# A change to a kernel

A Trainium2 kernel in raw Bass. Each change is traced through the code before it is run; then its result is given, and at the end why.

## The inputs

The reference program's inputs, by name, type and shape:

~~~text
x: float32 [2, 256, 128]
ctx_1024: float32 [2, 512, 128]
g_xattn: float32 [1]
g_ffn: float32 [1]
L0_xattn_Wq1: float32 [128, 512]
L0_xattn_Wk1: float32 [128, 512]
L0_xattn_Wv1: float32 [128, 512]
L0_xattn_Wk2: float32 [128, 512]
L0_xattn_Wv2: float32 [128, 512]
L0_xattn_Wo: float32 [512, 128]
L0_xattn_bo: float32 [128]
L0_ffn_gate_w: float32 [128, 8]
L0_ffn_gate_b: float32 [8]
L0_ffn_w1: float32 [8, 128, 512]
L0_ffn_b1: float32 [8, 512]
L0_ffn_w2: float32 [8, 512, 128]
L0_ffn_b2: float32 [8, 128]
L0_ffn_ws1: float32 [128, 512]
L0_ffn_bs1: float32 [512]
L0_ffn_ws2: float32 [512, 128]
L0_ffn_bs2: float32 [128]
~~~

## The kernel

This version passes the check below. Parts that the changes do not touch are left out, as marked.

~~~python
from contextlib import ExitStack
from math import log
from struct import pack, unpack
import concourse.bass as bass
from concourse import mybir
F32 = mybir.dt.float32
F16 = mybir.dt.float16
ALU = mybir.AluOpType
ACT = mybir.ActivationFunctionType
AX_X = mybir.AxisListType.X
P = 128
B = 2
T1 = 256
T2 = 512
D = 128
HEADS = 8
DH = 64
INNER = HEADS * DH
PAIRS = HEADS // 2
KEYS = T1 + T2
KT = KEYS // P
QT = T1 // P
NT = B * QT
NH = B * HEADS
E = 8
NE = E + 1
HID = 512
HC = HID // P
NW = 6
WK2, WK1, WQ, WV2, WV1, WO = range(NW)
RING = 4
EORDER = [E] + list(range(E))
EPS = 1e-5
S_ACTV = 64.0
S_W = 1024.0
S_SCORE = S_ACTV * S_ACTV
SHIFT_ROW = S_SCORE
SHIFT_PAIR, = unpack("<f", pack("<ee", SHIFT_ROW, SHIFT_ROW))
P_SCALE = S_ACTV
SHIFT_P = log(P_SCALE) * DH ** 0.5
NONE = -3.0e38
PICKED = 3.0e38
ST_LAG = 2
HI_LAG = 3
PV_LAG = 4
FFN0 = NH + ST_LAG
NF = B * NE
STEPS = FFN0 + NF + 4
TAIL0 = [HEADS + PV_LAG, NH + PV_LAG + 1]
BIAS_STEP = 10
EARLY = 3
FSPLIT0 = 15
TAIL_O0, TAIL_O1, TAIL_WO, TAIL_X, TAIL_GATE, TAIL_COMB, TAIL_B2 = TAIL_STAGES = (0, 1, 2, 4, 5, 7, 8)
def late_items(i, q):
    if i >= len(LATE_PLAN):
        return range(0)
    counts = [c for step in LATE_PLAN for c in step]
    n = NI - LATE + sum(counts[:2 * i + q])
    return range(n, n + counts[2 * i + q])
def place(h):
    return h % 2 * PAIRS + h // 2
def tail_of(i):
    return [(b, i - TAIL0[b]) for b in range(B) if i - TAIL0[b] in TAIL_STAGES]
def plan_items():
    items = [("tc", 0), ("tx", 0)]
    for p in range(PAIRS):
        items += [("k", 0, p), ("q", p)]
    items += [("v", 0, 0), ("tc", 1)]
    items += [("v", 0, t) for t in range(1, KT)]
    items += [("v", 1, t) for t in range(KT - LAST_V)]
    items += [("k", 1, p) for p in range(PAIRS)]
    items += [("v", 1, t) for t in range(KT - LAST_V, KT)]
    return items
LAST_V = 2
ITEMS = plan_items()
NI = len(ITEMS)
WARM_START, WARM_LAYERNORM, WARM_STEP = 14, 9, 8
LATE_PLAN = [(2, 2), (2, 1), (0, 1), (0, 1)]
LATE_SLOT = [1, 2, 3, 1, 2, 1, 2, 3, 3]
LATE = len(LATE_SLOT)
SLOT = [(n - (NI - LATE)) % 4 for n in range(NI - LATE)] + LATE_SLOT
def before(n, slot):
    return max([m + 1 for m in range(n) if SLOT[m] == slot], default=0)
SPLIT_BEFORE = {1: [WK2, WK1], 2: [WQ], 5: [WV2], 8: [WV1], 10: [WO]}
SPLIT_ORDER = [w for n in sorted(SPLIT_BEFORE) for w in SPLIT_BEFORE[n]]
BY_POOL = [WV2, WO]
SPLIT_AT = {w: sum(1 for v in SPLIT_ORDER[:SPLIT_ORDER.index(w) + 1] if v not in BY_POOL) for w in SPLIT_ORDER}
GROUPS = [[(0, 1), (1, PAIRS)], [(0, 2), (2, PAIRS)]]
def group_of(b, p):
    return max(p0 for p0, _ in GROUPS[b] if p0 <= p)
LO_LAST = NH - 1
def lo_tiles(j):
    return 3 if j < LO_LAST else 0
def pool_lo(j, g):
    return 2 * j + g + 1 - max(0, j - LO_LAST + (g == 1)) if j >= 0 else 0
HB = 3
SHARED_LO = range(NF - 1, NF)
def shared(k):
    return sum(1 for m in SHARED_LO if m < k)
def hi_count(k):
    return k + shared(k)
def hid_parts(k):
    return [(0, HC // 2), (HC // 2, HC)] if k in SHARED_LO else [(0, HC)]
def shifts_before(n):
    return sum(1 for u, m in MISC.items() if m < n and u[0] == "shift")
def plan_misc():
    uses = []
    for i in range(STEPS):
        if 1 <= i <= NH:
            uses.append(("shift", i - 1))
        if i == BIAS_STEP:
            uses.append(("b1", 0))
        for b, s in tail_of(i):
            uses.append((s, b))
    return {u: n for n, u in enumerate(uses)}
MISC = plan_misc()
def block_kernel(nc, x, ctx_in, g_xattn, g_ffn, Wq1, Wk1, Wv1, Wk2, Wv2, Wo, bo,
                 gate_w, gate_b, w1, b1, w2, b2, ws1, bs1, ws2, bs2, out):
    stack = ExitStack()
    with stack:
        def sb(name, shape, dt):
            return stack.enter_context(nc.sbuf_tensor(name, shape, dt))
        def sem(name):
            return stack.enter_context(nc.semaphore(name))
# ... lines 125 to 128 left out
        prob_two = prob_all[:, 2 * 3 * T1:].rearrange("p (a t n) -> p a t n", a=2, t=3)
        def prob(j, g):
            return (prob_one, prob_two)[g][:, j % 2]
        xT = sb("xT", [P, 2, B * T1], F16)
        cT = sb("cT", [P, 2, B * T2], F16)
        ring = sb("ring", [P, RING, 2, 512], F32)
        wa = sb("wa", [P, 2, NW, 512], F16)
        wf = sb("wf", [P, 2, NE, 2, 512], F16)
        kab = sb("kab", [P, 2, HEADS, KEYS], F16)
        k_a = kab[:, 0]
        k_b = kab[:, 1]
        kflat = kab[:, :, :, :].rearrange("p a h n -> p (a h n)")
        hid = kflat[:, 0:4096].bitcast(F32).rearrange("p (u n) -> p u n", u=2)
        hid_hi = kflat[:, 4096:7168].rearrange("p (u n) -> p u n", u=HB)
        hid_lo = kflat[:, 7168:10240].rearrange("p (u n) -> p u n", u=HB)
        k_nat = sb("k_nat", [P, 2, PAIRS, KEYS], F16)
        qab = sb("qab", [P, 2, HEADS, B * T1], F16)
        q_a = qab[:, 0]
        q_b = qab[:, 1]
        qo = sb("qo", [P, 2, 4, 512], F16)
        q_nat = qo
        oT = qo
        v_hi = sb("v_hi", [P, B * KT, HEADS, DH + 1], F16)
        v_lo = sb("v_lo", [P, B * KT, HEADS, DH], F16)
        p_hi = sb("p_hi", [P, 3, KT, T1], F16)
# ... lines 154 to 156 left out
        acc = sb("acc", [P, NT, D], F32)
# ... lines 158 to 176 left out
        c_sw = sb("c_sw", [P, 1], F32)
# ... lines 178 to 184 left out
        gdiff = sb("gdiff", [P, NT], F32)
        gexp = sb("gexp", [P, NT], F32)
        gsum = sb("gsum", [P, NT], F32)
        gtop = sb("gtop", [P, NT, 2], F32)
        comb = sb("comb", [P, NT, NE], F32)
        comb_s = sb("comb_s", [P, NT, NE], F32)
        combT = cT[0:NE, 0, :].bitcast(F32)
        banks = stack.enter_context(nc.psum_tensor("banks", [P, 8, 512], F32))
        def span(first, n):
            return banks[:, first:first + 2, :].rearrange("p a n -> p (a n)")[:, 0:n]
        o_ps = banks[:, 6, 0:QT * (DH + 1)].rearrange("p (q d) -> p q d", q=QT)
        misc = banks[:, 7, :]
        ld_x, ld_small, ld_rows = sem("ld_x"), sem("ld_small"), sem("ld_rows")
        ld_ctx = [sem(f"ld_ctx{b}") for b in range(B)]
        wp_hi, wp_scaled, wp_lo = sem("wp_hi"), sem("wp_scaled"), sem("wp_lo")
        ld_w = [sem(f"ld_w{w}") for w in range(NW)]
        ld_f = [sem(f"ld_f{j}") for j in range(NE)]
        zeros_ready = sem("zeros_ready")
        consts = sem("consts")
        pool_chain = sem("pool_chain")
        dve_chain = sem("dve_chain")
        var_ready = sem("var_ready")
        rstd_ready = sem("rstd_ready")
        xn_ready = sem("xn_ready")
        tanh_done = sem("tanh_done")
# ... lines 210 to 219 left out
        exp_done = sem("exp_done")
        ph_act = sem("ph_act")
        pl_done = sem("pl_done")
        pd_done = sem("pd_done")
        pv_ps = sem("pv_ps")
        o_done = sem("o_done")
        misc_ps = sem("misc_ps")
        misc_hi = sem("misc_hi")
        misc_done = sem("misc_done")
        gexp_go, gexp_done = sem("gexp_go"), sem("gexp_done")
        comb_ready = sem("comb_ready")
        e_scaled, e_hi, e_lo = sem("e_scaled"), sem("e_hi"), sem("e_lo")
        f_hi, f_lo = sem("f_hi"), sem("f_lo")
        h_ps = sem("h_ps")
        gelu_done = sem("gelu_done")
        hh_done, hl_done = sem("hh_done"), sem("hl_done")
        hd_done = sem("hd_done")
        y_ps = sem("y_ps")
        y_done = sem("y_done")
        stored = sem("stored")
        x_d = x.rearrange("b (t p) d -> p (b t) d", p=P)
        ctx_d = ctx_in.rearrange("b (t p) d -> b p t d", p=P)
        out_d = out.rearrange("b (t p) d -> b p t d", p=P)
        w_d = {WK2: Wk2, WK1: Wk1, WQ: Wq1, WV2: Wv2, WV1: Wv1}
        def ring_a(w):
            n = SPLIT_ORDER.index(w)
            return ring[:, n // 2, n % 2, :]
        def ring_f(j):
            return ring[:, (3 + j) % RING]
        def wait_split(engine, w):
            if w in BY_POOL:
                engine.wait_ge(wp_lo, BY_POOL.index(w) + 1)
            else:
                engine.wait_ge(w_lo, SPLIT_AT[w])
        def ctx_cols(b, t):
            return slice(b * T2 + t * P, b * T2 + (t + 1) * P)
        def item_out(n):
            kind = ITEMS[n][0]
            return span(2 * SLOT[n], KEYS if kind == "k" else 512)
        block = stack.enter_context(nc.Block())
        @block.sync
        def _(sp):
            def load_a(w):
                dst = ring_a(w)
                if w == WO:
                    sp.dma_start(dst.rearrange("p (c n) -> p c n", n=D),
                                 Wo.rearrange("(c p) n -> p c n", p=P)).then_inc(ld_w[w], 16)
                else:
                    sp.dma_start(dst, w_d[w]).then_inc(ld_w[w], 16)
            def load_f(j):
# ... lines 270 to 277 left out
                elif j >= RING + EARLY:
                    sp.wait_ge(f_lo, j - RING - EARLY + 1)
                sp.dma_start(slot[:, 0, :], src1).then_inc(ld_f[j], 16)
                sp.dma_start(slot[:, 1, :].rearrange("p (c n) -> p c n", n=D),
# ... lines 282 to 292 left out
            def stack_k(b, p0, p1):
                done = k_st[b * PAIRS + p0]
                n = p1 - p0
                sp.wait_ge(item_lo, ITEMS.index(("k", b, p1 - 1)) + 1)
                if b > 0:
                    sp.wait_ge(score_ps, 2 * 2 * p1)
                for half in range(2):
                    src = slice(DH * half, DH * half + DH)
                    heads = slice(place(2 * p0 + half), place(2 * p1 + half - 2) + 1)
                    sp.dma_start(kab[0:DH, :, heads, :],
                                 k_nat[src, 0:1, p0:p1, :].broadcast_to([DH, 2, p1 - p0, KEYS])).then_inc(done, 16)
                    sp.dma_start(kab[DH:P, 0, heads, :], k_nat[src, 1, p0:p1, :]).then_inc(done, 16)
            def stack_q(p0, p1):
                done = q_st[p0]
                sp.wait_ge(item_lo, ITEMS.index(("q", p1 - 1)) + 1)
                for half in range(2):
                    src = slice(DH * half, DH * half + DH)
                    heads = slice(place(2 * p0 + half), place(2 * p1 + half - 2) + 1)
                    sp.dma_start(qab[0:DH, :, heads, :], q_nat[src, :, p0:p1, :]).then_inc(done, 16)
                    sp.dma_start(qab[DH:P, 0, heads, :], q_nat[src, 0, p0:p1, :]).then_inc(done, 16)
# ... lines 313 to 329 left out
            for b in range(B):
                sp.wait_ge(y_done, QT * NE * (b + 1))
                sp.dma_start(out_d[b], acc[:, QT * b:QT * b + QT, :]).then_inc(stored, 16)
            sp.wait_ge(stored, 16 * B)
        @block.gpsimd
        def _(pool):
            n = 0
            def link(ins):
                nonlocal n
                n += 1
                ins.then_inc(pool_chain, 1)
                pool.wait_ge(pool_chain, n)
            nc.gpsimd.memset(c_mhalf[:, :], -0.5).then_inc(consts, 1)
            link(nc.gpsimd.memset(ident[:, :], 0.0))
            nc.gpsimd.affine_select(out=ident[:, :], in_=ident[:, :], compare_op=ALU.not_equal, fill=1.0,
                                    base=0, pattern=[[-1, P]], channel_multiplier=1).then_inc(consts, 1)
            pool.wait_ge(consts, 2)
            nc.gpsimd.memset(k_b[DH:DH + 1, :, :].bitcast(F32), SHIFT_PAIR).then_inc(consts, 1)
            pool.wait_ge(consts, 3)
            pool.wait_ge(var_ready, 1)
            nc.gpsimd.tensor_tensor(rstd[:, 0:NT], vare[:, 0:NT], c_mhalf[:, 0:NT], ALU.pow).then_inc(rstd_ready, 1)
            pool.wait_ge(rstd_ready, 1)
            nc.gpsimd.memset(v_hi[:, :, :, DH:DH + 1], S_ACTV).then_inc(consts, 1)
            link(nc.gpsimd.memset(c_sw[:, :], S_W))
            link(nc.gpsimd.memset(c_e[:, :], 2.718281828459045))
            nc.gpsimd.memset(logit[:, :, :], NONE).then_inc(consts, 1)
            nc.gpsimd.memset(pick8[:, :, :], NONE).then_inc(consts, 1)
            nc.gpsimd.memset(comb[:, :, :], 1.0).then_inc(consts, 1)
            def split_early(j):
                pool.wait_ge(ld_f[j], 32)
                src = ring_f(j).rearrange("p a n -> p (a n)")
                hi = wf[:, 0, EORDER[j], :, :].rearrange("p a n -> p (a n)")
                s_w = c_sw[:, :].broadcast_to([P, 2 * 512])
                nc.gpsimd.tensor_tensor(hi, src, s_w, ALU.mult).then_inc(e_hi, 1)
                pool.wait_ge(e_hi, j + 1)
                nc.gpsimd.tensor_tensor(src, src, s_w, ALU.mult).then_inc(e_scaled, 1)
                pool.wait_ge(e_scaled, j + 1)
                nc.gpsimd.tensor_tensor(wf[:, 1, EORDER[j], :, :].rearrange("p a n -> p (a n)"), src, hi,
                                        ALU.subtract).then_inc(e_lo, 1)
            def split_by_pool(w):
                n = BY_POOL.index(w)
                s_w = c_sw[:, :].broadcast_to([P, 512])
                pool.wait_ge(ld_w[w], 16)
                nc.gpsimd.tensor_tensor(wa[:, 0, w, :], ring_a(w), s_w, ALU.mult).then_inc(wp_hi, 1)
                pool.wait_ge(wp_hi, n + 1)
                nc.gpsimd.tensor_tensor(ring_a(w), ring_a(w), s_w, ALU.mult).then_inc(wp_scaled, 1)
                pool.wait_ge(wp_scaled, n + 1)
                nc.gpsimd.tensor_tensor(wa[:, 1, w, :], ring_a(w), wa[:, 0, w, :], ALU.subtract).then_inc(wp_lo, 1)
            split_by_pool(WV2)
            split_early(0)
            pool.wait_ge(tanh_done, 1)
            pool.wait_ge(ld_small, 48)
            link(nc.gpsimd.tensor_scalar(bo_sb[:, :], bo_sb[:, :], gates[:, 2:3], None, ALU.mult))
            pool.wait_ge(xn_ready, NT)
            for t in range(NT):
                nc.gpsimd.tensor_tensor(x_sb[:, t, :], x_sb[:, t, :], bo_sb[:, :], ALU.add).then_inc(xb_done, 1)
            def prob_lo(j, g):
                pool.wait_ge(ph_act, 2 * j + g + 1)
                n = lo_tiles(j) if g else 3
                dst = slice(3 * g, 3 * g + n)
                nc.gpsimd.tensor_tensor(p_lo[:, j % 3, dst, :], prob(j, g)[:, 0:n, :], p_hi[:, j % 3, dst, :],
                                        ALU.subtract).then_inc(pl_done, 1)
            for j in range(1, EARLY):
                if j == EARLY - 1:
                    split_by_pool(WO)
                split_early(j)
            for i in range(STEPS):
                if 0 <= i - HI_LAG < NH:
                    prob_lo(i - HI_LAG, 0)
                    if lo_tiles(i - HI_LAG) > 0:
                        prob_lo(i - HI_LAG, 1)
                for b, s in tail_of(i - 1):
                    if s == TAIL_WO:
                        t = NT + QT * b
                        pool.wait_ge(var_ready, 2 + b)
                        nc.gpsimd.tensor_tensor(rstd[:, t:t + QT], vare[:, t:t + QT], c_mhalf[:, t:t + QT],
                                                ALU.pow).then_inc(rstd_ready, 1)
                    if s == TAIL_GATE:
                        pool.wait_ge(gexp_go, b + 1)
                        nc.gpsimd.tensor_tensor(gexp[:, QT * b:QT * b + QT], c_e[:, :],
                                                gdiff[:, QT * b:QT * b + QT], ALU.pow).then_inc(gexp_done, 1)
                k = i - FFN0 - 1
                if 0 <= k < NF:
                    pool.wait_ge(hh_done, hi_count(k) + 1)
                    c0, c1 = hid_parts(k)[0]
                    cols = slice(c0 * T1, c1 * T1)
                    nc.gpsimd.tensor_tensor(hid_lo[:, k % HB, cols], hid[:, k % 2, cols], hid_hi[:, k % HB, cols],
                                            ALU.subtract).then_inc(hl_done, 1)
        @block.scalar
        def _(act):
            def split_a(w):
                act.wait_ge(ld_w[w], 16)
                nc.scalar.activation(wa[:, 0, w, :], ring_a(w), ACT.Copy, scale=S_W).then_inc(w_hi, 1)
            def tanh_gates():
                act.wait_ge(ld_small, 48)
                nc.scalar.activation(gates[:, 2:4], gates[:, 0:2], ACT.Tanh).then_inc(tanh_done, 1)
            def item_of(n):
                item = ITEMS[n]
                for w in SPLIT_BEFORE.get(n, []):
                    if w not in BY_POOL:
                        split_a(w)
                if n == 8:
                    tanh_gates()
                act.wait_ge(item_ps, n + 1)
                src = item_out(n)
                kind = item[0]
# ... lines 436 to 439 left out
                elif kind == "k":
                    _, b, p = item
                    if b > 0:
                        act.wait_ge(k_st[group_of(0, p)], 64)
                    dst, s = k_nat[:, 0, p, :], 1.0 / S_W
                elif kind == "q":
                    dst, s = q_nat[:, 0, item[1], :], 1.0 / S_W
                else:
                    _, b, t = item
                    dst, s = v_hi[:, b * KT + t, :, 0:DH], 1.0 / S_W
                    src = src.rearrange("p (h d) -> p h d", d=DH)
                nc.scalar.activation(dst, src, ACT.Copy, scale=s).then_inc(item_hi, 1)
            for n in range(NI - LATE):
                item_of(n)
            def exp_half(j, g):
                act.wait_ge(score_ps, 2 * j + g + 1)
                if j >= 2:
                    act.wait_ge(pl_done, pool_lo(j - 2, g))
                nc.scalar.activation(prob(j, g), span(2 + 2 * g, 3 * T1).rearrange("p (t n) -> p t n", t=3), ACT.Exp,
                                     scale=DH ** -0.5 / S_SCORE).then_inc(exp_done, 1)
            def make_hi(j, g):
                act.wait_ge(exp_done, 2 * j + g + 1)
                if j >= 3:
                    act.wait_ge(pv_ps, QT * (j - 2))
                nc.scalar.activation(p_hi[:, j % 3, 3 * g:3 * g + 3, :], prob(j, g), ACT.Copy).then_inc(ph_act, 1)
            for i in range(STEPS):
                for n in late_items(i, 0):
# ... lines 467 to 470 left out
                for b, s in tail_of(i - 1):
                    if s in (TAIL_O0, TAIL_O1):
                        act.wait_ge(misc_ps, MISC[(s, b)] + 1)
                        t = QT * b + s
                        nc.scalar.activation(oT[:, 0, t, :], misc, ACT.Copy, scale=S_ACTV).then_inc(misc_hi, 1)
                    if s == TAIL_X:
                        act.wait_ge(misc_ps, MISC[(s, b)] + 1)
                        nc.scalar.activation(x2h[:, 0, b * T1:(b + 1) * T1], misc[:, 0:T1], ACT.Copy,
                                             scale=S_ACTV).then_inc(misc_hi, 1)
                j = i - ST_LAG
                if 0 <= j < NH:
                    exp_half(j, 0)
                    make_hi(j, 0)
                if i >= ST_LAG:
                    for n in late_items(i, 1):
                        item_of(n)
                if 0 <= j < NH:
                    exp_half(j, 1)
                    make_hi(j, 1)
                k = i - FFN0
                if 0 <= k < NF:
                    e = EORDER[k % NE]
                    if k >= 2:
                        act.wait_ge(hl_done, k - 1)
                        if shared(k - 1) > 0:
                            act.wait_ge(hd_done, shared(k - 1))
                    for c in range(HC):
                        act.wait_ge(h_ps, HC // 2 * k + c // 2 + 1)
                        nc.scalar.activation(hid[:, k % 2, c * T1:(c + 1) * T1],
                                             span(2 * (k % 2), HC * T1)[:, c * T1:(c + 1) * T1], ACT.Gelu,
                                             bias=b1T[:, e * HC + c:e * HC + c + 1],
                                             scale=1.0 / (S_ACTV * S_W)).then_inc(gelu_done, 1)
                j = i - FSPLIT0
                if EARLY <= j < NE:
                    act.wait_ge(ld_f[j], 32)
                    nc.scalar.activation(wf[:, 0, EORDER[j], :, :], ring_f(j), ACT.Copy, scale=S_W).then_inc(f_hi, 1)
        @block.vector
        def _(dve):
            n_chain = 0
            n_mhi = 0
            def mark(ins):
                nonlocal n_chain
                n_chain += 1
                ins.then_inc(dve_chain, 1)
            def settle():
                dve.wait_ge(dve_chain, n_chain)
            def link(ins):
                mark(ins)
                settle()
            def row_statistics(src, first, tiles):
                for t in range(tiles):
                    mark(nc.vector.bn_stats(stats[:, first + t, :], src[:, t, :]))
                settle()
                for t in range(tiles):
                    mark(nc.vector.bn_aggr(mv[:, first + t, :], stats[:, first + t, :]))
                settle()
                nc.vector.tensor_scalar(vare[:, first:first + tiles], mv[:, first:first + tiles, 1], EPS, None,
                                        ALU.add).then_inc(var_ready, 1)
            def normalise_rows(src, first, tiles, phase):
                dve.wait_ge(rstd_ready, phase)
                for t in range(tiles):
                    nc.vector.tensor_scalar(xn[:, (first + t) % NT, :], src[:, t, :], mv[:, first + t, 0:1],
                                            rstd[:, first + t:first + t + 1], ALU.subtract,
                                            ALU.mult).then_inc(xn_ready, 1)
            def split_a(w):
                dve.wait_ge(w_hi, SPLIT_AT[w])
                nc.vector.scalar_tensor_tensor(out=wa[:, 1, w, :], in0=ring_a(w), scalar=S_W, in1=wa[:, 0, w, :],
                                               op0=ALU.mult, op1=ALU.subtract).then_inc(w_lo, 1)
            def item_of(n):
                item = ITEMS[n]
                if item[0] == "tx":
                    normalise_rows(x_sb, 0, NT, 1)
                for w in SPLIT_BEFORE.get(n, []):
                    if w not in BY_POOL:
                        split_a(w)
                dve.wait_ge(item_hi, n + 1)
                src = item_out(n)
                kind = item[0]
# ... lines 549 to 563 left out
                nc.vector.scalar_tensor_tensor(out=dst, in0=src, scalar=s, in1=hi, op0=ALU.mult,
                                               op1=ALU.subtract).then_inc(item_lo, 1)
            nc.vector.memset(zeros[:, :], 0.0).then_inc(zeros_ready, 1)
            dve.wait_ge(ld_x, 16)
            row_statistics(x_sb, 0, NT)
            for n in range(NI - LATE):
                item_of(n)
            dve.wait_ge(tanh_done, 1)
            mark(nc.vector.tensor_scalar(scales[:, 0:1], gates[:, 2:3], 1.0 / (S_ACTV * S_W), None, ALU.mult))
            mark(nc.vector.tensor_scalar(scales[:, 1:2], gates[:, 3:4], 1.0 / S_W, None, ALU.mult))
            def take_max(i, q):
                dve.wait_ge(max_ps, QT * i + q + 1)
                nc.vector.tensor_reduce(nmax[:, i, q:q + 1], span(0, KEYS), AX_X, ALU.max,
                                        negate=True).then_inc(max_done, 1)
            def reciprocals(j):
                dve.wait_ge(pv_ps, QT * (j + 1))
                mark(nc.vector.reciprocal(rsum[:, j, :], o_ps[:, :, DH]))
            def normalise(j):
                b, h = divmod(j, HEADS)
                settle()
                nc.vector.tensor_tensor(o_sb[:, QT * b:QT * b + QT, h * DH:(h + 1) * DH], o_ps[:, :, 0:DH],
                                        rsum[:, j, :].unsqueeze(2).broadcast_to([P, QT, DH]),
                                        ALU.mult).then_inc(o_done, 1)
            def lo_of_misc(dst, hi, n):
                nc.vector.scalar_tensor_tensor(out=dst, in0=misc[:, 0:n], scalar=S_ACTV, in1=hi, op0=ALU.mult,
                                               op1=ALU.subtract).then_inc(misc_done, 1)
            def tail_first(b, s):
# ... lines 591 to 593 left out
                if s == TAIL_COMB:
# ... lines 595 to 604 left out
                    nc.vector.tensor_scalar(comb_s[:, tiles, :], comb[:, tiles, :], scales[:, 1:2], None,
                                            ALU.mult).then_inc(comb_ready, 1)
                    dve.wait_ge(comb_ready, b + 1)
            def tail(b, s):
                nonlocal n_mhi
                tiles = slice(QT * b, QT * b + QT)
                cols = slice(b * T1, (b + 1) * T1)
                dve.wait_ge(misc_ps, MISC[(s, b)] + 1)
                if s in (TAIL_O0, TAIL_O1, TAIL_X):
                    n_mhi += 1
                    dve.wait_ge(misc_hi, n_mhi)
                if s in (TAIL_O0, TAIL_O1):
                    t = QT * b + s
                    lo_of_misc(oT[:, 1, t, :], oT[:, 0, t, :], INNER)
                elif s == TAIL_WO:
                    dve.wait_ge(xb_done, NT)
                    nc.vector.scalar_tensor_tensor(
                        out=acc[:, tiles, :].rearrange("p t d -> p (t d)"), in0=misc[:, 0:QT * D],
                        scalar=scales[:, 0:1], in1=x_sb[:, tiles, :].rearrange("p t d -> p (t d)"),
                        op0=ALU.mult, op1=ALU.add).then_inc(misc_done, 1)
                    dve.wait_ge(misc_done, MISC[(s, b)] + 1 - shifts_before(MISC[(s, b)]))
                    row_statistics(acc[:, tiles, :], NT + QT * b, QT)
                elif s == TAIL_X:
                    link(nc.vector.tensor_copy(x2T[:, cols], misc[:, 0:T1]))
                    lo_of_misc(x2h[:, 1, cols], x2h[:, 0, cols], T1)
                elif s == TAIL_GATE:
                    nc.vector.tensor_tensor(logit[:, tiles, 0:E], misc[:, 0:QT * E].rearrange("p (t e) -> p t e", e=E),
                                            gb[:, :].unsqueeze(1).broadcast_to([P, QT, E]),
                                            ALU.add).then_inc(misc_done, 1)
                    dve.wait_ge(misc_done, MISC[(s, b)] + 1 - shifts_before(MISC[(s, b)]))
                    for t in range(QT * b, QT * b + QT):
                        mark(nc.vector.max(top8[:, t, :], logit[:, t, 0:E]))
                    settle()
                    mark(nc.vector.tensor_copy(pick8[:, tiles, 0:2], top8[:, tiles, 0:2]))
                    nc.vector.tensor_tensor(gdiff[:, tiles], top8[:, tiles, 1], top8[:, tiles, 0],
                                            ALU.subtract).then_inc(gexp_go, 1)
                    mark(nc.vector.tensor_tensor(first[:, tiles, :], logit[:, tiles, 0:E],
                                                 top8[:, tiles, 0:1].broadcast_to([P, QT, E]), ALU.is_equal))
# ... lines 643 to 648 left out
                elif s == TAIL_COMB:
                    nc.vector.tensor_copy(combT[:, cols], misc[0:NE, 0:T1]).then_inc(misc_done, 1)
                elif s == TAIL_B2:
                    nc.vector.scalar_tensor_tensor(
                        out=acc[:, tiles, :].rearrange("p t d -> p (t d)"), in0=misc[:, 0:QT * D],
                        scalar=gates[:, 3:4], in1=acc[:, tiles, :].rearrange("p t d -> p (t d)"),
                        op0=ALU.mult, op1=ALU.add).then_inc(misc_done, 1)
                    dve.wait_ge(misc_done, MISC[(s, b)] + 1 - shifts_before(MISC[(s, b)]))
            def shift_out(j):
                dve.wait_ge(misc_ps, MISC[("shift", j)] + 1)
                b, h = divmod(j, HEADS)
                nc.vector.tensor_scalar(q_b[DH:DH + 1, place(h), b * T1:(b + 1) * T1], misc[0:1, 0:T1],
                                        1.0 / SHIFT_ROW, SHIFT_P, ALU.mult, ALU.add).then_inc(shift_done, 1)
            def last_lo(j):
                dve.wait_ge(ph_act, 2 * j + 2)
                n = lo_tiles(j)
                nc.vector.tensor_tensor(p_lo[:, j % 3, 3 + n:6, :], prob(j, 1)[:, n:, :], p_hi[:, j % 3, 3 + n:6, :],
                                        ALU.subtract).then_inc(pd_done, 1)
            for i in range(STEPS):
                k = i - FFN0 - 1
                if 0 <= k < NF:
                    if k >= HB:
                        dve.wait_ge(y_ps, k - HB + 1)
                    for c0, c1 in hid_parts(k):
                        dve.wait_ge(gelu_done, HC * k + c1)
                        cols = slice(c0 * T1, c1 * T1)
                        nc.vector.tensor_copy(hid_hi[:, k % HB, cols], hid[:, k % 2, cols]).then_inc(hh_done, 1)
                    if k in SHARED_LO:
                        dve.wait_ge(hh_done, hi_count(k + 1))
                        nc.vector.tensor_tensor(hid_lo[:, k % HB, cols], hid[:, k % 2, cols],
                                                hid_hi[:, k % HB, cols], ALU.subtract).then_inc(hd_done, 1)
                if i < NH:
                    take_max(i, 0)
                for n in late_items(i, 0):
                    item_of(n)
                for b, s in tail_of(i - 1):
                    tail(b, s)
                for b, s in tail_of(i):
                    tail_first(b, s)
                if i < NH:
                    take_max(i, 1)
                if 1 <= i <= NH:
                    shift_out(i - 1)
# ... lines 692 to 695 left out
                if 0 <= i - PV_LAG < NH:
                    normalise(i - PV_LAG)
                for n in late_items(i, 1):
                    item_of(n)
                k = i - FFN0 - 3
                if 0 <= k < NF:
                    b, e = k // NE, EORDER[k % NE]
                    dve.wait_ge(y_ps, k + 1)
                    for t in range(QT):
                        if k >= 1:
                            dve.wait_ge(y_done, QT * (k - 1) + t + 1)
                        nc.vector.scalar_tensor_tensor(
                            out=acc[:, QT * b + t, :], in0=banks[:, 4 + k % 2, t * D:(t + 1) * D],
                            scalar=comb_s[:, QT * b + t, e:e + 1], in1=acc[:, QT * b + t, :],
                            op0=ALU.mult, op1=ALU.add).then_inc(y_done, 1)
                j = i - FSPLIT0 - 1
                if EARLY <= j < NE:
                    dve.wait_ge(f_hi, j - EARLY + 1)
                    e = EORDER[j]
                    nc.vector.scalar_tensor_tensor(
                        out=wf[:, 1, e, :, :].rearrange("p a n -> p (a n)"),
                        in0=ring_f(j).rearrange("p a n -> p (a n)"), scalar=S_W,
                        in1=wf[:, 0, e, :, :].rearrange("p a n -> p (a n)"),
                        op0=ALU.mult, op1=ALU.subtract).then_inc(f_lo, 1)
                if i == BIAS_STEP:
                    dve.wait_ge(misc_ps, MISC[("b1", 0)] + 1)
                    nc.vector.tensor_copy(b1T[:, :], misc[:, 0:NE * HC]).then_inc(misc_done, 1)
        @block.tensor
        def _(pe):
            def three(dst, w, a, start=True, stop=True):
                nc.tensor.matmul(dst, w[0], a[0], start=start, stop=False)
                nc.tensor.matmul(dst, w[0], a[1], start=False, stop=False)
                return nc.tensor.matmul(dst, w[1], a[0], start=False, stop=stop)
            def w_pair(w, cols):
                return wa[:, 0, w, cols], wa[:, 1, w, cols]
            def x_pair(cols):
                return xT[:, 0, cols], xT[:, 1, cols]
            def c_pair(cols):
                return cT[:, 0, cols], cT[:, 1, cols]
            def keep_warm(n, bank):
                for _ in range(n):
                    nc.tensor.matmul(banks[:, bank, 0:256], zeros[:, 0:P], zeros[:, :],
                                     start=True, stop=True)
# ... lines 739 to 741 left out
            def read_out(n):
                if n > 0:
                    pe.wait_ge(item_lo, n)
# ... lines 745 to 786 left out
            def max_scores(i, q):
                b, h = divmod(i, HEADS)
                if q == 0:
                    pe.wait_ge(k_st[b * PAIRS + group_of(b, h // 2)], 64)
                    pe.wait_ge(q_st[group_of(0, h // 2)], 64)
                if i + q > 0:
                    pe.wait_ge(max_done, QT * i + q)
                h = place(h)
                queries = q_a[0:DH, h, b * T1 + q * P:b * T1 + (q + 1) * P]
                nc.tensor.matmul(span(0, KEYS)[:, 0:T2], queries, k_a[0:DH, h, 0:T2], start=True, stop=True)
                nc.tensor.matmul(span(0, KEYS)[:, T2:KEYS], queries, k_a[0:DH, h, T2:KEYS], start=True,
                                 stop=True).then_inc(max_ps, 1)
# ... lines 799 to 815 left out
            def bank7_free(use):
                n = MISC[use]
                shifts = shifts_before(n)
                if shifts > 0:
                    pe.wait_ge(shift_done, shifts)
                if n - shifts > 0:
                    pe.wait_ge(misc_done, n - shifts)
            def shift_row(i):
                pe.wait_ge(max_done, QT * (i + 1))
                bank7_free(("shift", i))
                for q in range(QT):
                    last = nc.tensor.transpose(misc[0:1, q * P:(q + 1) * P], nmax[:, i, q:q + 1], ident[:, :])
                last.then_inc(misc_ps, 1)
            def values(j, q):
                b, h = divmod(j, HEADS)
                if q == 0:
                    pe.wait_ge(pl_done, pool_lo(j, 0))
                    if j >= 1:
                        pe.wait_ge(o_done, j)
                cols = slice(q * P, (q + 1) * P)
                for t in range(KT):
# ... lines 837 to 844 left out
                    last = nc.tensor.matmul(o_ps[:, q, :], pl, vh, start=False, stop=(t == KT - 1),
                                            skip_group_check=True)
                last.then_inc(pv_ps, 1)
            def tail(b, s):
                bank7_free((s, b))
                if s in (TAIL_O0, TAIL_O1):
                    pe.wait_ge(o_done, HEADS * (b + 1))
                    for c in range(INNER // P):
                        last = nc.tensor.transpose(misc[:, c * P:(c + 1) * P],
# ... lines 854 to 877 left out
                else:
                    for q in range(QT):
                        at = b * T1 + q * P
                        last = nc.tensor.matmul(misc[:, q * D:(q + 1) * D], combT[:, at:at + P], b2_rows[:, :],
                                                start=True, stop=True)
                last.then_inc(misc_ps, 1)
            for i in range(STEPS):
                k = i - FFN0
                if 0 <= k < NF:
                    b, e = k // NE, EORDER[k % NE]
                    if k == 0:
                        pe.wait_ge(max_done, QT * NH)
                    if k == 1:
                        pe.wait_ge(exp_done, 2 * NH)
                    if k >= 2:
                        pe.wait_ge(gelu_done, HC * (k - 1))
                    if k < EARLY:
                        pe.wait_ge(e_lo, k + 1)
                    elif k < NE:
                        pe.wait_ge(f_lo, k - EARLY + 1)
                    if k % NE == 0:
                        n = MISC[(TAIL_X, b)] + 1
                        pe.wait_ge(misc_done, n - shifts_before(n))
                    tok = slice(b * T1, (b + 1) * T1)
                    for c in range(HC):
                        cols = slice(c * P, (c + 1) * P)
                        last = three(span(2 * (k % 2), HC * T1)[:, c * T1:(c + 1) * T1],
                                     (wf[:, 0, e, 0, cols], wf[:, 1, e, 0, cols]),
                                     (x2h[:, 0, tok], x2h[:, 1, tok]))
                        if c % 2 == 1:
                            last.then_inc(h_ps, 1)
                if i < NH:
                    if i == ST_LAG:
                        read_out(before(late_items(i, 1)[0], 3))
                        keep_warm(WARM_STEP, 6)
                    if i == 0:
                        read_out(before(NI, 0))
                        pe.wait_ge(consts, 7)
                    max_scores(i, 0)
# ... lines 917 to 931 left out
                    shift_row(i - 1)
                for n in late_items(i, 1):
                    item_of(n)
                if 0 <= i - ST_LAG < NH:
                    if i == ST_LAG:
                        read_out(before(NI, 2))
                    scores(i - ST_LAG, 1)
                if 0 <= i - PV_LAG < NH:
                    values(i - PV_LAG, 1)
                k = i - FFN0 - 2
                if 0 <= k < NF:
                    e = EORDER[k % NE]
                    pe.wait_ge(hl_done, k + 1)
                    if k >= 2:
                        pe.wait_ge(y_done, QT * (k - 1))
                    for q in range(QT):
                        for c in range(HC):
                            if q == 0 and c == HC // 2 and k in SHARED_LO:
                                pe.wait_ge(hd_done, shared(k) + 1)
                            at = c * T1 + q * P
                            cols = slice(c * P, (c + 1) * P)
                            last = three(banks[:, 4 + k % 2, q * D:(q + 1) * D],
                                         (hid_hi[:, k % HB, at:at + P], hid_lo[:, k % HB, at:at + P]),
                                         (wf[:, 0, e, 1, cols], wf[:, 1, e, 1, cols]),
                                         start=(c == 0), stop=(c == HC - 1))
                    last.then_inc(y_ps, 1)
                if i == BIAS_STEP:
                    pe.wait_ge(ld_rows, 96)
                    bank7_free(("b1", 0))
                    nc.tensor.transpose(misc[:, 0:NE * HC], b1_rows[:, :],
                                        ident[0:NE * HC, 0:NE * HC]).then_inc(misc_ps, 1)
                for b, s in tail_of(i):
                    tail(b, s)
_INS = ['x', 'ctx_1024', 'g_xattn', 'g_ffn', 'L0_xattn_Wq1', 'L0_xattn_Wk1', 'L0_xattn_Wv1', 'L0_xattn_Wk2',
        'L0_xattn_Wv2', 'L0_xattn_Wo', 'L0_xattn_bo', 'L0_ffn_gate_w', 'L0_ffn_gate_b', 'L0_ffn_w1', 'L0_ffn_b1',
        'L0_ffn_w2', 'L0_ffn_b2', 'L0_ffn_ws1', 'L0_ffn_bs1', 'L0_ffn_ws2', 'L0_ffn_bs2']
_OUTS = [((B, T1, D), 'float32')]
def kernel(**inputs):
# ... lines 970 to 975 left out
    for name in _INS:
        a = _np.ascontiguousarray(inputs[name])
        arrays[f"in_{name}_dram"] = a
        args.append(nc.dram_tensor(f"in_{name}_dram", a.shape, _mybir.dt.from_np(a.dtype), kind="ExternalInput").ap())
    for i, (shape, dtype) in enumerate(_OUTS):
        dt = _mybir.dt.from_np(_np.dtype(dtype))
        args.append(nc.dram_tensor(f"out_{i}_dram", shape, dt, kind="ExternalOutput").ap())
# ... lines 983 to 987 left out
~~~

## The check

Each version is built for the chip and then run in the instruction-level simulator with its race detector on. The run must end, and the outputs must be finite and agree with the reference within bounds. A version can fail by a data race, a semaphore race, a deadlock, NaN or inf, wrong values, a read of memory that it has not written, or a refusal by the build. The simulator fills memory that was never written with NaN and refuses most reads of bytes that still belong to an earlier tile. The race detector takes semaphore waits and drains, with what follows from them, as order. Queue order serves between TensorE's matmuls and transposes, except in the row-tile case below; on another engine it does not order a compute instruction's write after an earlier compute instruction's read, whatever the distance. It also counts as data races, when nothing orders them, two engines on one PSUM bank and 32-partition quadrant, reads included; two matmuls from different row tiles of one tiling mode into one bank and quadrant; and two Pool instructions in which different Q7 cores both read or both write the same 16 partitions, the cores being counted from each operand's start partition. A wait on an engine's compute instruction covers its earlier compute instructions. Most reads of SBUF or PSUM bytes last written under another tensor's name are refused, padding included.

## Change 1, to the kernel above

~~~diff
--- before.py
+++ after.py
@@ -94,13 +94,11 @@
 def pool_lo(j, g):
     return 2 * j + g + 1 - max(0, j - LO_LAST + (g == 1)) if j >= 0 else 0
 HB = 3
-SHARED_LO = range(NF - 1, NF)
-def shared(k):
-    return sum(1 for m in SHARED_LO if m < k)
-def hi_count(k):
-    return k + shared(k)
-def hid_parts(k):
-    return [(0, HC // 2), (HC // 2, HC)] if k in SHARED_LO else [(0, HC)]
+SPANS = 3
+HALF = HC // 2 * T1
+SCALED_BY_ACT = [6, 7, 8]
+def scaled_by_act(j):
+    return sum(1 for m in SCALED_BY_ACT if m <= j)
 def shifts_before(n):
     return sum(1 for u, m in MISC.items() if m < n and u[0] == "shift")
 def plan_misc():
@@ -138,7 +136,6 @@
         k_a = kab[:, 0]
         k_b = kab[:, 1]
         kflat = kab[:, :, :, :].rearrange("p a h n -> p (a h n)")
-        hid = kflat[:, 0:4096].bitcast(F32).rearrange("p (u n) -> p u n", u=2)
         hid_hi = kflat[:, 4096:7168].rearrange("p (u n) -> p u n", u=HB)
         hid_lo = kflat[:, 7168:10240].rearrange("p (u n) -> p u n", u=HB)
         k_nat = sb("k_nat", [P, 2, PAIRS, KEYS], F16)
@@ -194,6 +191,11 @@
             return banks[:, first:first + 2, :].rearrange("p a n -> p (a n)")[:, 0:n]
         o_ps = banks[:, 6, 0:QT * (DH + 1)].rearrange("p (q d) -> p q d", q=QT)
         misc = banks[:, 7, :]
+        def hid(k):
+            return span(2 * (k % SPANS), HC * T1)
+        def y_out(k, q):
+            at = k % 2 * QT * D + q * D
+            return banks[:, 6, at:at + D]
         ld_x, ld_small, ld_rows = sem("ld_x"), sem("ld_small"), sem("ld_rows")
         ld_ctx = [sem(f"ld_ctx{b}") for b in range(B)]
         wp_hi, wp_scaled, wp_lo = sem("wp_hi"), sem("wp_scaled"), sem("wp_lo")
@@ -230,10 +232,11 @@
         comb_ready = sem("comb_ready")
         e_scaled, e_hi, e_lo = sem("e_scaled"), sem("e_hi"), sem("e_lo")
         f_hi, f_lo = sem("f_hi"), sem("f_lo")
+        f_scaled_act, f_scaled_pool = sem("f_scaled_act"), sem("f_scaled_pool")
         h_ps = sem("h_ps")
         gelu_done = sem("gelu_done")
-        hh_done, hl_done = sem("hh_done"), sem("hl_done")
-        hd_done = sem("hd_done")
+        hh_act, hh_dve = sem("hh_act"), sem("hh_dve")
+        hl_done = sem("hl_done")
         y_ps = sem("y_ps")
         y_done = sem("y_done")
         stored = sem("stored")
@@ -389,6 +392,17 @@
                 dst = slice(3 * g, 3 * g + n)
                 nc.gpsimd.tensor_tensor(p_lo[:, j % 3, dst, :], prob(j, g)[:, 0:n, :], p_hi[:, j % 3, dst, :],
                                         ALU.subtract).then_inc(pl_done, 1)
+            def split_late(j):
+                src = ring_f(j).rearrange("p a n -> p (a n)")
+                hi, lo = [wf[:, a, EORDER[j], :, :].rearrange("p a n -> p (a n)") for a in range(2)]
+                if j in SCALED_BY_ACT:
+                    pool.wait_ge(f_scaled_act, scaled_by_act(j))
+                else:
+                    pool.wait_ge(f_hi, j - EARLY + 1)
+                    nc.gpsimd.tensor_tensor(src, src, c_sw[:, :].broadcast_to([P, 2 * 512]),
+                                            ALU.mult).then_inc(f_scaled_pool, 1)
+                    pool.wait_ge(f_scaled_pool, j - EARLY + 1 - scaled_by_act(j))
+                nc.gpsimd.tensor_tensor(lo, src, hi, ALU.subtract).then_inc(f_lo, 1)
             for j in range(1, EARLY):
                 if j == EARLY - 1:
                     split_by_pool(WO)
@@ -408,13 +422,9 @@
                         pool.wait_ge(gexp_go, b + 1)
                         nc.gpsimd.tensor_tensor(gexp[:, QT * b:QT * b + QT], c_e[:, :],
                                                 gdiff[:, QT * b:QT * b + QT], ALU.pow).then_inc(gexp_done, 1)
-                k = i - FFN0 - 1
-                if 0 <= k < NF:
-                    pool.wait_ge(hh_done, hi_count(k) + 1)
-                    c0, c1 = hid_parts(k)[0]
-                    cols = slice(c0 * T1, c1 * T1)
-                    nc.gpsimd.tensor_tensor(hid_lo[:, k % HB, cols], hid[:, k % 2, cols], hid_hi[:, k % HB, cols],
-                                            ALU.subtract).then_inc(hl_done, 1)
+                j = i - FSPLIT0
+                if EARLY <= j < NE:
+                    split_late(j)
         @block.scalar
         def _(act):
             def split_a(w):
@@ -490,20 +500,23 @@
                 k = i - FFN0
                 if 0 <= k < NF:
                     e = EORDER[k % NE]
-                    if k >= 2:
-                        act.wait_ge(hl_done, k - 1)
-                        if shared(k - 1) > 0:
-                            act.wait_ge(hd_done, shared(k - 1))
                     for c in range(HC):
                         act.wait_ge(h_ps, HC // 2 * k + c // 2 + 1)
-                        nc.scalar.activation(hid[:, k % 2, c * T1:(c + 1) * T1],
-                                             span(2 * (k % 2), HC * T1)[:, c * T1:(c + 1) * T1], ACT.Gelu,
+                        cols = slice(c * T1, (c + 1) * T1)
+                        nc.scalar.activation(hid(k)[:, cols], hid(k)[:, cols], ACT.Gelu,
                                              bias=b1T[:, e * HC + c:e * HC + c + 1],
                                              scale=1.0 / (S_ACTV * S_W)).then_inc(gelu_done, 1)
+                    act.wait_ge(gelu_done, HC * (k + 1))
+                    if k >= HB:
+                        act.wait_ge(y_ps, k - HB + 1)
+                    nc.scalar.activation(hid_hi[:, k % HB, HALF:], hid(k)[:, HALF:], ACT.Copy).then_inc(hh_act, 1)
                 j = i - FSPLIT0
                 if EARLY <= j < NE:
                     act.wait_ge(ld_f[j], 32)
                     nc.scalar.activation(wf[:, 0, EORDER[j], :, :], ring_f(j), ACT.Copy, scale=S_W).then_inc(f_hi, 1)
+                    if j in SCALED_BY_ACT:
+                        act.wait_ge(f_hi, j - EARLY + 1)
+                        nc.scalar.activation(ring_f(j), ring_f(j), ACT.Copy, scale=S_W).then_inc(f_scaled_act, 1)
         @block.vector
         def _(dve):
             n_chain = 0
@@ -669,14 +682,14 @@
                 if 0 <= k < NF:
                     if k >= HB:
                         dve.wait_ge(y_ps, k - HB + 1)
-                    for c0, c1 in hid_parts(k):
-                        dve.wait_ge(gelu_done, HC * k + c1)
-                        cols = slice(c0 * T1, c1 * T1)
-                        nc.vector.tensor_copy(hid_hi[:, k % HB, cols], hid[:, k % 2, cols]).then_inc(hh_done, 1)
-                    if k in SHARED_LO:
-                        dve.wait_ge(hh_done, hi_count(k + 1))
-                        nc.vector.tensor_tensor(hid_lo[:, k % HB, cols], hid[:, k % 2, cols],
-                                                hid_hi[:, k % HB, cols], ALU.subtract).then_inc(hd_done, 1)
+                    dve.wait_ge(gelu_done, HC * k + HC // 2)
+                    nc.vector.tensor_copy(hid_hi[:, k % HB, 0:HALF], hid(k)[:, 0:HALF]).then_inc(hh_dve, 1)
+                    dve.wait_ge(hh_dve, k + 1)
+                    nc.vector.tensor_tensor(hid_lo[:, k % HB, 0:HALF], hid(k)[:, 0:HALF], hid_hi[:, k % HB, 0:HALF],
+                                            ALU.subtract).then_inc(hl_done, 1)
+                    dve.wait_ge(hh_act, k + 1)
+                    nc.vector.tensor_tensor(hid_lo[:, k % HB, HALF:], hid(k)[:, HALF:], hid_hi[:, k % HB, HALF:],
+                                            ALU.subtract).then_inc(hl_done, 1)
                 if i < NH:
                     take_max(i, 0)
                 for n in late_items(i, 0):
@@ -705,18 +718,9 @@
                         if k >= 1:
                             dve.wait_ge(y_done, QT * (k - 1) + t + 1)
                         nc.vector.scalar_tensor_tensor(
-                            out=acc[:, QT * b + t, :], in0=banks[:, 4 + k % 2, t * D:(t + 1) * D],
+                            out=acc[:, QT * b + t, :], in0=y_out(k, t),
                             scalar=comb_s[:, QT * b + t, e:e + 1], in1=acc[:, QT * b + t, :],
                             op0=ALU.mult, op1=ALU.add).then_inc(y_done, 1)
-                j = i - FSPLIT0 - 1
-                if EARLY <= j < NE:
-                    dve.wait_ge(f_hi, j - EARLY + 1)
-                    e = EORDER[j]
-                    nc.vector.scalar_tensor_tensor(
-                        out=wf[:, 1, e, :, :].rearrange("p a n -> p (a n)"),
-                        in0=ring_f(j).rearrange("p a n -> p (a n)"), scalar=S_W,
-                        in1=wf[:, 0, e, :, :].rearrange("p a n -> p (a n)"),
-                        op0=ALU.mult, op1=ALU.subtract).then_inc(f_lo, 1)
                 if i == BIAS_STEP:
                     dve.wait_ge(misc_ps, MISC[("b1", 0)] + 1)
                     nc.vector.tensor_copy(b1T[:, :], misc[:, 0:NE * HC]).then_inc(misc_done, 1)
@@ -887,10 +891,10 @@
                     b, e = k // NE, EORDER[k % NE]
                     if k == 0:
                         pe.wait_ge(max_done, QT * NH)
-                    if k == 1:
-                        pe.wait_ge(exp_done, 2 * NH)
-                    if k >= 2:
-                        pe.wait_ge(gelu_done, HC * (k - 1))
+                    if k in (1, 2):
+                        pe.wait_ge(exp_done, 2 * NH - 2 + k)
+                    if k >= SPANS:
+                        pe.wait_ge(hl_done, 2 * (k - SPANS + 1))
                     if k < EARLY:
                         pe.wait_ge(e_lo, k + 1)
                     elif k < NE:
@@ -901,7 +905,7 @@
                     tok = slice(b * T1, (b + 1) * T1)
                     for c in range(HC):
                         cols = slice(c * P, (c + 1) * P)
-                        last = three(span(2 * (k % 2), HC * T1)[:, c * T1:(c + 1) * T1],
+                        last = three(hid(k)[:, c * T1:(c + 1) * T1],
                                      (wf[:, 0, e, 0, cols], wf[:, 1, e, 0, cols]),
                                      (x2h[:, 0, tok], x2h[:, 1, tok]))
                         if c % 2 == 1:
@@ -941,16 +945,18 @@
                 k = i - FFN0 - 2
                 if 0 <= k < NF:
                     e = EORDER[k % NE]
-                    pe.wait_ge(hl_done, k + 1)
+                    pe.wait_ge(hl_done, 2 * k + 1)
+                    if k == 0:
+                        pe.wait_ge(o_done, NH)
                     if k >= 2:
                         pe.wait_ge(y_done, QT * (k - 1))
                     for q in range(QT):
                         for c in range(HC):
-                            if q == 0 and c == HC // 2 and k in SHARED_LO:
-                                pe.wait_ge(hd_done, shared(k) + 1)
+                            if q == 0 and c == HC // 2:
+                                pe.wait_ge(hl_done, 2 * k + 2)
                             at = c * T1 + q * P
                             cols = slice(c * P, (c + 1) * P)
-                            last = three(banks[:, 4 + k % 2, q * D:(q + 1) * D],
+                            last = three(y_out(k, q),
                                          (hid_hi[:, k % HB, at:at + P], hid_lo[:, k % HB, at:at + P]),
                                          (wf[:, 0, e, 1, cols], wf[:, 1, e, 1, cols]),
                                          start=(c == 0), stop=(c == HC - 1))
~~~

### Trace

1. The diff, in order.
- Helpers: `SHARED_LO`, `shared`, `hi_count` and `hid_parts` go; `SPANS = 3`, `HALF = 512`, `SCALED_BY_ACT` and `scaled_by_act` come.
- The SBUF `hid` view goes; `hid(k)` is PSUM `span(2 * (k % SPANS), 1024)`, and `y_out(k, q)` is bank 6, columns `k % 2 * 256 + q * 128`.
- Semaphores: `hh_done` and `hd_done` go; `hh_act`, `hh_dve`, `f_scaled_act` and `f_scaled_pool` come.
- Pool: gains `split_late`, loses the `hid_lo` subtraction.
- Scalar: Gelu in place in PSUM, a Copy of the second half to `hid_hi`, ring scaling for j = 6, 7, 8.
- Vector: first-half copy, both `hid_lo` halves; reads `y_out`; loses the late weight split.
- Tensor: waits for k = 1, 2 and k >= 3 change; `y_out` is the destination; `o_done` wait at k = 0; `hl_done` counts double.

2. Weight splits. Pool trips j = 3..8 run at i = 18..23, as do the Scalar trips.
- For j = 3, 4, 5, Pool waits `f_hi` 1, 2, 3, so the Scalar read of the ring is over. It scales in place, waits `f_scaled_pool` 1, 2, 3 (`scaled_by_act` is 0), and subtracts.
- For j = 6, 7, 8, Scalar waits `f_hi` 4, 5, 6 on its own read, scales in place, and raises `f_scaled_act` to 1, 2, 3. Pool waits exactly those, which also covers the `hi` write before it.
- Refill of a ring slot is gated in `load_f` by `f_lo`, j - 6, for j >= 7: j = 7 waits for 1, the split of j = 3, the same slot since (3+3)%4 = (3+7)%4 = 2. The left-out part of `load_f` is untouched. The Tensor wait `f_lo` k - 2 still counts one increment per split, all from Pool. These orders hold.

3. Do the hidden spans start on free banks? k = 0 uses banks 0-1 after `max_done` 32. k = 1 uses banks 2-3 after `exp_done` 2*16-2+1 = 31, which is the first half of score 15, read from `span(2, ...)`. k = 2 uses banks 4-5 after 32, the second half. k = 3 returns to banks 0-1 after `hl_done` 2, and k = 17 (banks 4-5) waits `hl_done` 30, the count after k = 14. Each last Vector read precedes reuse. The Scalar reads precede it too, because the second `hl_done` of each trip follows the `hh_act` wait. Closed by those counts.

4. Bank conflicts inside a span. For k = 0, columns 0-511 are bank 0 and 512-1023 are bank 1.
- `h_ps` rises after c = 1 and c = 3, so Scalar does Gelu in bank 0 while Tensor writes bank 1.
- Vector waits `gelu_done` 4k+2 and reads bank 0 only; Scalar is then in bank 1.
- Scalar waits `gelu_done` 4(k+1) before its Copy out of bank 1, and Vector enters bank 1 only after `hh_act` k+1.
Every handover within the span is waited on. The PSUM writes are fp32, and Scalar and Vector may both read and write PSUM; Pool no longer touches the hidden values, which it could not read there.

5. `hid_hi` and `hid_lo` reuse, HB = 3. At k = 3 both Scalar and Vector wait `y_ps` 1, so the second-layer matmuls of k = 0 are done; at k = 17 they wait 15. Tensor reads the first half after `hl_done` 2k+1 and the second after 2k+2. The wait at 2k+1 covers the first-half `hh_dve` copy, and 2k+2 lies behind `hh_act`. The first write at k = 0 follows Gelu, hence Tensor matmuls issued after the last scores, so the K storage below is no longer in use.

6. Can the waits close a cycle? Vector at step 18+1+k needs Gelu and `hh_act` of k, produced by Scalar at step 18+k. Scalar at k = 3 needs `y_ps` 1, from Tensor step 20. Tensor at step 20 needs `hl_done` 1 and 2 (Vector step 19) and `o_done` 16 (`normalise(15)`, also Vector step 19). Tensor at step 21, k = 3, needs `hl_done` 2, already issued. Pool at 18..23 waits on Scalar splits in the same steps. No edge points to a later step.

7. Bank 6 for the second-layer output. `o_ps` lives there; the first `y_out` matmul waits `o_done` 16, so the attention reads are finished. Then k = 0 occupies columns 0-255 and k = 1 columns 256-511, of the same bank and all four quadrants. Previously they were in banks 4 and 5. Does anything order Vector's read of y(0) against Tensor's write of y(1)?

8. Trace of k = 0 and 1. Tensor finishes y(0) and raises `y_ps` to 1. In step 21 it issues the hidden matmuls of k = 3 (`hl_done` 2 and its weights), then y(1): `pe.wait_ge(hl_done, 3)`, later 4. The line `if k >= 2: pe.wait_ge(y_done, QT * (k - 1))` does not apply at k = 1. Vector gives `hl_done` 3 and 4 at step 20. It reads y(0) at step 21 (i - 18 - 3 = 0), after `dve.wait_ge(y_ps, 1)` and after the step's own hidden trip for k = 2. So Vector has already released y(1) before it issues the read of y(0). Tensor does not wait for `y_done` 2, and Vector does not wait for `y_ps` 2: its other wait before that read, `hh_act` 3, depends on Scalar at k = 2, which has no `y_ps` wait.

9. A middle trip: could later waits mend it? At k = 9, Tensor waits `y_done` 16, which covers y(0) to y(7), and `hl_done` 19 and 20, issued at Vector step 28. The read of y(8) is at Vector step 29, after `y_ps` 9 and behind the hidden trip of k = 10, whose `y_ps` waits ask for at most 8. Neither side waits for the other. At k = 17, Tensor waits `y_done` 32, covering y(0) to y(15), and y(16) stays open likewise. Disjoint columns do not help: the Trainium skill's page on PSUM says that a TensorE write and a VectorE read of the same bank and quadrant collide even at disjoint columns, and that guarding must be by bank and quadrant rather than by address.

10. Weighing. Semaphore counts, reuse of spans, the splits and the absence of a cycle all hold in the printed lines. The bank 6 fault is structural and present for all 17 neighbouring pairs: no path of waits joins the read of y(k-1) to the write of y(k), so a detector based on waits should report it at k = 1 on any schedule. The column halves protect the values by address but not the bank. The forecast is a data race in the form of a PSUM bank conflict.

Verdict before the run: it fails with a data race (chance of passing: 4 in 100).

### Result

The version failed with a data race.

~~~text
PsumBankConflict: PSUM bank conflict (core 0): DVE READ(banks) and the earlier PE WRITE(banks) both use PSUM bank 6, partitions 0-31, and nothing orders them: the earlier instruction is PE instruction #1140 and engine DVE is only synchronized with PE instructions through #1104.
Prior Instruction I-2809 :  PE Matmult out=[dt.float32@banks_set+3456:[[4096, 128], [1, 128]]] in=[dt.float16@wf_set+896:[[18432, 128], [1, 128]], dt.float16@kab_set+9088:[[12288, 128], [1, 128]]] start_tensor_calc=False stop_tensor_calc=True tile_size=(128, 128) tile_position=(0, 0)  update:S[y_ps]++1
Current Instruction I-1094 : DVE TensorScalarPtr wait:S[y_ps]>=1 out=[dt.float32@acc_set:[[512, 128], [1, 128]]] in=[dt.float32@banks_set+3072:[[4096, 128], [1, 128]], dt.float32@comb_s_set+8:[[36, 128], [1, 1]], dt.float32@acc_set:[[512, 128], [1, 128]]] op0=AluOpType.mult reverse0=False op1=AluOpType.add reverse1=False apply_transpose=False is_tensor_scalar_addr=False is_scalar_tensor_tensor=True is_tensor_tensor_scan=False negate_second_output=False  update:S[y_done]++1
~~~

## Trying a fix

Steps 7 to 9 found this. PE #1140 (I-2809), at `banks_set+3456`, is the last matmul of y(1); the DVE read at `banks_set+3072` is y(0). Both sit in bank 6. A repair can hold each y(k) write until y(k-1) is read: `y_done` at `QT * k`, from k = 1.

~~~diff
--- before.py
+++ after.py
@@ -949,6 +949,6 @@
                     if k == 0:
                         pe.wait_ge(o_done, NH)
-                    if k >= 2:
-                        pe.wait_ge(y_done, QT * (k - 1))
+                    if k >= 1:
+                        pe.wait_ge(y_done, QT * k)
                     for q in range(QT):
                         for c in range(HC):
~~~

Both reads of y(k-1) now precede the first write of y(k), and `y_ps` already orders the other direction. The new risk is a cycle: Tensor step 20+k waits for Vector's read in step 20+k. That read needs `y_ps` k and the hidden trip k+1, both fed by Tensor step 19+k, so no printed wait closes a cycle. The left-out lines of `tail_first` and a fault hidden behind the first remain possible. Chance of passing: 90 in 100.

The patched version passed the check.

The pass confirms that `y_done` at `QT * k`, from k = 1, orders the reported pair and closes no cycle in the simulator; the patched version was not run on a chip. It cures the fault and keeps the bank 6 layout, but gives up overlap between a trip's matmuls and the previous read. The wait is for that layout: `banks[:, 4 + k % 2, ...]` needed no such wait. The forecast left `tail_first` open, and the run found no cycle there.

## Why change 1 failed

The deciding rule, stated by the check and by the Trainium skill's page on PSUM, is that two engines may not use one bank and quadrant unordered, disjoint columns included. Before the change, `banks[:, 4 + k % 2, ...]` put neighbouring trips in different banks, so a guard that lagged two trips was enough.

On a chip an overlap can raise `PSUM_COLLISION` and spoil the read, by that page; not run.

The trace in hindsight. The forecast of failure was right, and by the real cause. Steps 7 and 8 decided it: they found bank 6 shared, the `k >= 2` guard absent at k = 1, and `hl_done` 3 and 4 raised before the read of y(0).

Step 8 is false in "its other wait before that read, `hh_act` 3": at step 21 Vector also waits `gelu_done` 10 and, in `tail(0, TAIL_B2)`, `misc_ps`. That tail is issued before y(1), so the finding stands.

Step 2 leans on a partly left-out `load_f`. The failing run settles the k = 1 pair only. The patched version keeps the late splits and the three hidden spans, and its pass supports steps 2, 3 and 6 in the simulator.

To carry over. When double-buffered PSUM outputs are moved from two banks into column halves of one, recheck each reuse wait by bank and quadrant: a guard that lags two trips no longer separates the write of one trip from the read of the trip before.
